# A change to a kernel

A Trainium2 kernel in raw Bass. Each change is traced through the code before it is run; then its result is given, and at the end why.

## The inputs

The reference program's inputs, by name, type and shape:

~~~text
L0_attn_x: float32 [16, 256, 128]
L0_attn_Wq: float32 [128, 128]
L0_attn_Wk: float32 [128, 128]
L0_attn_Wv: float32 [128, 128]
L0_ffn_ln1_w: float32 [128]
L0_ffn_ln1_b: float32 [128]
L0_ffn_ln2_w: float32 [128]
L0_ffn_ln2_b: float32 [128]
L0_ffn_w_qkv: float32 [128, 384]
L0_ffn_b_qkv: float32 [384]
L0_ffn_w_o: float32 [128, 128]
L0_ffn_b_o: float32 [128]
L0_ffn_w_gate: float32 [128, 8]
L0_ffn_w1: float32 [8, 128, 512]
L0_ffn_b1: float32 [8, 512]
L0_ffn_w2: float32 [8, 512, 128]
L0_ffn_b2: float32 [8, 128]
L1_attn_P_q: float32 [16, 128, 64]
L1_attn_P_k: float32 [16, 128, 64]
L1_attn_P_v: float32 [16, 128, 64]
L1_attn_P_o: float32 [16, 128, 64]
L1_ffn_gate_w: float32 [16, 128]
L1_ffn_w1: float32 [16, 128, 256]
L1_ffn_w2: float32 [16, 256, 128]
~~~

## The kernel

This version passes the check below. Parts that the changes do not touch are left out, as marked.

~~~python
from contextlib import ExitStack
import concourse.bass as bass
from concourse import mybir
F32 = mybir.dt.float32
F32R = mybir.dt.float32r
BF16 = mybir.dt.bfloat16
I32 = mybir.dt.int32
U32 = mybir.dt.uint32
ALU = mybir.AluOpType
ACT = mybir.ActivationFunctionType
AX = mybir.AxisListType
ds = bass.ds
# ... lines 13 to 28 stand in the diff
""".split()
def build(nc, A, out):
    B, S, D = A["L0_attn_x"].shape
    NT = B * S // P
    QT = S // P
    HEADS = 16
    HD = D // HEADS
    GROUPS = 4
    UNITS = 8
    SCALE = 1.0 / float(HD) ** 0.5
    JOBS = 2 * B
    DK = A["L1_attn_P_q"].shape[2]
    DV = A["L1_attn_P_v"].shape[2]
    E0, _, F0 = A["L0_ffn_w1"].shape
    E1, _, F1 = A["L1_ffn_w1"].shape
    TOP = 2
    SLOTS = 256
    STEPS0 = NT * P * TOP // SLOTS + E0
    CAP = int(1.25 * NT * P * TOP / E1)
    CT = CAP // P
# ... lines 49 to 54 stand in the diff
    with ExitStack() as ctx:
        def sb(name, shape, dt=F32, into=ctx):
            return into.enter_context(nc.sbuf_tensor(name, shape, dt))
# ... lines 58 to 62 left out
        e_stored = [s["e_stored0"], s["e_stored1"]]
# ... lines 64 to 66 left out
        X = sb("X", [P, NT, D])
        XN = sb("XN", [P, NT, D])
        YN = sb("YN", [P, NT, D])
        HB = sb("HB", [P, NT, D])
        stats = sb("stats", [P, NT, 6])
        st = sb("st", [P, 6, NT])
        ident = sb("ident", [P, P])
        identb = sb("identb", [P, P], BF16)
        ones = sb("ones", [P, P])
        before = sb("before", [P, P])
# ... lines 77 to 79 left out
        lnw = sb("lnw", [P, 4])
# ... lines 81 to 83 left out
        wqkv = [sb(f"wqkv{a}", [P, 3, D]) for a in range(2)]
        b1T = sb("b1T", [P, E0 * F0 // P])
        b2all = sb("b2all", [P, E0, D])
        wg = [sb("wg0", [P, E0]), sb("wg1", [P, E1])]
        AH = sb("AH", [P, HEADS, D])
        PoT = sb("PoT", [P, HEADS // 2, D])
        Pv = sb("Pv", [P, HEADS * DV])
        xs = [sb(f"xs{a}", [P, QT, D]) for a in range(2)]
        xT = [sb(f"xT{a}", [P, S]) for a in range(2)]
        revi = sb("revi", [P, E1], I32)
        rev = sb("rev", [P, E1])
        stepi = sb("stepi", [P, STEPS0], I32)
        stepf = sb("stepf", [P, STEPS0])
        dumpi = sb("dumpi", [P, NT, TOP], I32)
        dump = sb("dump", [P, NT, TOP])
        capi = sb("capi", [P, E1], I32)
        capb = sb("capb", [P, E1])
# ... lines 101 to 108 left out
        cnti = sb("cnti", [P, E0], I32)
        emapf = sb("emapf", [P, STEPS0])
        emap = sb("emap", [P, STEPS0], I32)
        def expert_buffers(into):
# ... lines 113 to 123 stand in the diff
            PqT = sb("PqT", [P, HEADS // 2, D], F32, early)
            PkT = sb("PkT", [P, HEADS // 2, D], F32, early)
        with ExitStack() as routing:
            LG = sb("LG", [P, NT, E1], F32, routing)
            OH = sb("OH", [P, TOP, NT, E1], F32, routing)
            RK = sb("RK", [P, NT, E1], F32, routing)
            TA = sb("TA", [P, NT, E1], F32, routing)
# ... lines 131 to 139 stand in the diff
            va = [sb(f"va{j}", [P, QT, HEADS, 32], F32, first) for j in range(4)]
            negm = [sb(f"negm{a}", [P, QT, HEADS], F32, first) for a in range(2)]
            mT = [sb(f"mT{a}", [HEADS, S], F32R, first) for a in range(2)]
            probs = sb("probs", [P, 2, 4, S], F32, first)
# ... lines 144 to 159 left out
        ps = ctx.enter_context(nc.psum_tensor("ps", [P, 8, 512], F32))
        ps_s, ps_t, ps_pv, ps_m = ps[:, 0:2, :], ps[:, 2:4, :], ps[:, 4:6, :], ps[:, 6:8, :]
        def flat(ap):
            return ap.rearrange("p a d -> p (a d)")
        block = ctx.enter_context(nc.Block())
        @block.sync
        def _(sp):
# ... lines 167 to 173 stand in the diff
                      for i, n in enumerate(("L0_ffn_ln1_w", "L0_ffn_ln1_b", "L0_ffn_ln2_w", "L0_ffn_ln2_b"))]
            loads += [(bqk[:, t:t + 1], A["L0_ffn_b_qkv"][t * D:(t + 1) * D].rearrange("(e a) -> e a", a=1)) for t in range(2)]
            loads += [(bv[:, :], A["L0_ffn_b_qkv"][2 * D:3 * D].rearrange("(a e) -> a e", a=1).broadcast_to([P, D])),
                      (bo[:, :], A["L0_ffn_b_o"].rearrange("(a e) -> a e", a=1).broadcast_to([P, D])),
                      (b2all[:, :, :], A["L0_ffn_b2"].rearrange("(a e) d -> a e d", a=1).broadcast_to([P, E0, D])),
                      (b1raw[:, :], A["L0_ffn_b1"].rearrange("e (f p) -> (e f) p", p=P)),
                      (wg[0][:, :], A["L0_ffn_w_gate"]), (wg1raw[:, :], A["L1_ffn_gate_w"])]
# ... lines 181 to 189 stand in the diff
                for c in range(0, n, 2048):
                    sp.dma_start(v[:, c:c + 2048], zeros[:, :]).then_inc(s["tables_zeroed"], 16)
            def stage(pas, q, j):
                q, j = q + j // 4, j % 4
                pas = pas if not isinstance(q, int) else q // (JOBS // 8)
                src = (YN, XN)[pas]
                if not isinstance(q, int) or 4 * q + j >= 2:
                    sp.wait_ge(s["xt_turned"], 4 * q + j - 1)
                sp.dma_start(xs[j % 2][:, :, :], src[:, ds(8 * q + 2 * j - 2 * B * pas, 2), :]).then_inc(xs_staged[j], 16)
# ... lines 199 to 205 left out
            def send_m(q, j):
                q, j = q + j // 4, j % 4
                sp.wait_ge(s["m_copied"], 4 * q + j + 1)
                for g in range(GROUPS):
                    sp.dma_start(rows[j][31:P:32, g, 0, :].bitcast(F32), mT[j % 2][4 * g:4 * g + 4, :].bitcast(F32)).then_inc(m_sent[j], 16)
            def job(pas, q, j, more=4):
                send_m(q, j + 1)
                if more >= 4:
# ... lines 214 to 220 stand in the diff
            send_rows(0, 0)
            stage(0, 0, 2)
            send_rows(0, 1)
# ... lines 224 to 229 stand in the diff
                job(pas, q0, 0)
                with sp.Fori(q0, q0 + half_q - 2) as q:
                    for j in range(1, 5):
# ... lines 233 to 238 left out
            sp.wait_ge(s["scattered"], 16 * NT * TOP)
            sp.wait_ge(s["weights_ready"], 1)
            def load_x(i, p):
                sp.dma_start(ex[p]["x"][:, 0:2, :], xg[0][ds(i * SLOTS, SLOTS), :].rearrange("(k p) d -> p k d", p=P)).then_inc(x_in[p], 16)
            def load_up(e, p):
                sp.dma_start(ex[p]["w1"][:, :], A["L0_ffn_w1"][ds(e, 1), :, :].rearrange("a d f -> d (a f)")).then_inc(up_in[p], 16)
            def load_down(e, p):
                sp.dma_start(ex[p]["w2"][:, :, :], A["L0_ffn_w2"][ds(e, 1), :, :].rearrange("a (f p) d -> p (a f) d", p=P)).then_inc(down_in[p], 16)
# ... lines 247 to 256 left out
            def next_loads(i, p, up=True, x=True, down=True):
                if up:
                    e = expert_of(i + 2)
                    sp.wait_ge(s["e_hidden"], i + 1)
# ... lines 261 to 268 left out
            sp.wait_ge(s["e_hidden"], 1)
            load_x(2, 0)
            load_up(e, 0)
            sp.wait_ge(s["e_turned"], 2)
            load_x(3, 1)
            with sp.Fori(0, STEPS0 // 2 - 2) as h:
                for p in (1, 0):
                    next_loads(2 * h + 2 - p, p)
            next_loads(STEPS0 - 3, 1, x=False)
# ... lines 278 to 283 stand in the diff
            def stage1(b, p):
                if not isinstance(b, int):
                    sp.wait_ge(s["u_ready"], 5 * b - 9)
                sp.dma_start(xs[p][:, :, :], XN[:, ds(2 * b, 2), :]).then_inc(xs_staged[p], 16)
# ... lines 288 to 292 left out
            sp.wait_ge(s["scattered"], 32 * NT * TOP)
            sp.wait_ge(s["weights_ready"], 2)
            def load_tokens(e, p):
                sp.dma_start(ex[p]["x"][:, :, :], xg[1][ds(e * CAP, CAP), :].rearrange("(k p) d -> p k d", p=P)).then_inc(x_in[p], 16)
            def load_w1(e, p):
                sp.dma_start(ex[p]["w1"][:, 0:F1], A["L1_ffn_w1"][ds(e, 1), :, :].rearrange("a d f -> d (a f)")).then_inc(up_in[p], 16)
            def load_w2(e, p):
                sp.dma_start(ex[p]["w2"][:, 0:F1 // P, :], A["L1_ffn_w2"][ds(e, 1), :, :].rearrange("a (f p) d -> p (a f) d", p=P)).then_inc(down_in[p], 16)
            def store_expert(e, p):
                sp.wait_ge(s["e_added"], STEPS0 + e + 1)
# ... lines 303 to 327 left out
        def _(pool):
# ... lines 329 to 378 left out
            def diagonal(n, p):
# ... lines 380 to 385 left out
                pool.tensor_tensor(DG[p][:, 1], EX1[p][:, :, P:2 * P], eye, ALU.mult).then_inc(s["diag_masked"], 1)
# ... lines 387 to 393 left out
            for p in range(2):
                pool.wait_ge(e_stored[p], 16 * (STEPS0 // 2 + E1 // 2))
# ... lines 396 to 401 left out
                    m += 1
            for m in range(m, TOP * NT):
# ... lines 404 to 424 stand in the diff
                    act.wait_ge(s["pv_done"], 8 * n + u - 1)
                act.activation(probs[:, u % 2, :, :], ps_t.rearrange("p b (g q) -> p (b g) q", g=2), ACT.Exp,
                               scale=SCALE).then_inc(s["exp_done"], 1)
            def experts():
                def gelu0(i, p):
                    e = act.value_load(emap[0:1, ds(i, 1)], min_val=0, max_val=E0 - 1)
                    act.wait_ge(s["e_hidden"], i + 1)
                    if not isinstance(i, int) or i >= 2:
                        act.wait_ge(s["e_out"], i - 1)
# ... lines 434 to 436 left out
                    last.then_inc(s["e_gelu"], 1)
# ... lines 438 to 443 left out
            def attention(pas):
# ... lines 445 to 448 left out
                def job(n, first=False, new=False):
# ... lines 450 to 456 left out
                    act.activation(ctxT[:, :, :], ps_pv.rearrange("p b (c q) -> p (b c) q", c=2), ACT.Copy).then_inc(s["ct_copied"], 1)
# ... lines 458 to 470 left out
                if pas == 0:
                    copy_o(last3[-1])
# ... lines 473 to 489 stand in the diff
            def copy_u(b, g):
                if not (isinstance(b, int) and b == 0 and g < 2):
                    act.wait_ge(s["s1_ready"], 4 * b + g - 1)
                act.wait_ge(s["u_ready"], 5 * b + g + 2)
                act.activation(U[g % 2][:, :, :], ps_s.rearrange("p b (c q) -> p (b c) q", c=2), ACT.Copy).then_inc(s["u_copied"], 1)
# ... lines 495 to 508 left out
            def ahead(b, g):
                copy_u(b + (g + 2) // 4, (g + 2) % 4)
            def sequence(b, p, last=False):
                if not (isinstance(b, int) and b < 2):
                    act.wait_ge(s["share_ready"], b - 1)
                for g in range(4):
                    exps1(b, g, p)
# ... lines 516 to 524 stand in the diff
            sequence(1, 1)
            sequence(2, 0)
# ... lines 527 to 535 stand in the diff
            sequence(B - 1, 1, last=True)
        @block.vector
        def _(dve):
            steps = [0]
            def then(ins):
                steps[0] += 1
                ins.then_inc(s["dve_step"], 1)
# ... lines 543 to 582 stand in the diff
                n0 = 4 * q0
                def turn(n, p, pas=pas):
                    dve.wait_ge(s["xt_turned"], n + 1)
                    if pas == 1:
                        dve.tensor_copy(xT[p][:, :], ps_m[:, 1, 0:S]).then_inc(s["xt_copied"], 1)
                    else:
                        dve.tensor_scalar(xT[p][:, :], ps_m[:, 1, 0:S], lnw[:, 0:1], lnw[:, 1:2], ALU.mult, ALU.add).then_inc(s["xt_copied"], 1)
                def split(n, j, t, pas=pas):
# ... lines 591 to 593 left out
                    src = ps_m[:, 1, t * S:(t + 1) * S]
                    if pas == 1:
                        dve.tensor_copy(nat[p][:, hi, :], src).then_inc(s["qk_split"], 1)
                        dve.wait_ge(s["qk_split"], 4 * n + 2 * t + 1)
                        dve.tensor_tensor(nat[p][:, lo, :], src, nat[p][:, hi, :].bitcast(F32), ALU.subtract).then_inc(s["qk_split"], 1)
                    else:
                        dve.tensor_scalar(nat[p][:, hi, :], src, bqk[:, t:t + 1], None, ALU.add).then_inc(s["qk_split"], 1)
                        dve.wait_ge(s["qk_split"], 4 * n + 2 * t + 1)
                        dve.scalar_tensor_tensor(out=nat[p][:, lo, :], in0=src, scalar=bqk[:, t:t + 1], in1=nat[p][:, hi, :].bitcast(F32),
                                                 op0=ALU.add, op1=ALU.subtract).then_inc(s["qk_split"], 1)
                def keep_v(n, j, pas=pas):
                    vsrc = ps_m[:, 0, S:2 * S].rearrange("p (k h e) -> p k h e", k=QT, h=HEADS)
                    for k in range(QT):
                        if pas == 1:
# ... lines 608 to 618 stand in the diff
                def normalise(n):
                    dve.wait_ge(s["ct_turned"], n + 1)
                    dve.reciprocal(rec[:, :], ps_m.rearrange("p b (k r) -> p (b k) r", r=32)[:, :, HD]).then_inc(s["rec_done"], 1)
                    dve.wait_ge(s["rec_done"], n + 1)
                    for k in range(QT):
# ... lines 624 to 626 left out
                        for c in range(2):
                            dve.tensor_tensor(ok[:, c], wk[:, c, :, :, 0:HD], rk[:, c].unsqueeze(3).broadcast_to([P, 4, 2, HD]),
                                              ALU.mult).then_inc(s["o_ready"], 1)
                def add(n):
                    if pas == 0:
                        dve.wait_ge(s["wo_done"], n + 1)
                        h = HB[:, ds(2 * n, 2), :]
                        dve.tensor_tensor(h, ps_m[:, 0, S:2 * S].rearrange("p (k d) -> p k d", k=QT), h, ALU.add).then_inc(s["h_added"], 1)
# ... lines 635 to 637 left out
                    else:
                        dve.wait_ge(s["o_ready"], 4 * n + 4)
                        x = X[:, ds(2 * n - 2 * B, 2), :]
                        dve.tensor_tensor(x, x, o[:, :, :], ALU.add).then_inc(s["x_added"], 1)
                        dve.wait_ge(s["x_added"], n - B + 1)
                if pas == 0:
                    for j in range(3):
                        turn(j, j % 2)
# ... lines 646 to 654 stand in the diff
                    n, p = 4 * q + j, j % 2
                    of = pas if not isinstance(n, int) else (n + 3) // (JOBS // 2)
                    for u in range(UNITS):
# ... lines 658 to 721 left out
            def combine(l, half, parity):
# ... lines 723 to 725 left out
                for n in range(4):
# ... lines 727 to 731 left out
                    dve.scalar_tensor_tensor(out=x, in0=got[4 * parity + n][:, :], scalar=tw[:, k, ds(2 * h + t, 1)], in1=x,
                                             op0=ALU.mult, op1=ALU.add).then_inc(s["combined"], 1)
                    if k and l == 0:
                        dve.wait_ge(s["combined"], 4 * h + n + 1)
# ... lines 736 to 742 stand in the diff
                return ap.unsqueeze(2).broadcast_to([P, NT, E])
            def route(l):
                E = (E0, E1)[l]
                r0 = NT // 4 * l
                for n in range(NT // 4):
                    dve.wait_ge(s["rt_logits"], r0 + n + 1)
                    dve.tensor_copy(LG[:, 4 * n:4 * n + 4, 0:E], ps[:, 2 + n % 2, 0:4 * E].rearrange("p (k e) -> p k e", k=4)).then_inc(s["rt_kept"], 1)
                dve.wait_ge(s["rt_kept"], r0 + NT // 4)
                if l == 1:
                    dve.tensor_copy(tmp[:, 0, :], LG[:, :, 0]).then_inc(s["odds_ready"], 1)
            def ranking(l):
                E = (E0, E1)[l]
# ... lines 755 to 796 left out
                    dve.tensor_copy(b[:, 0:k, :], a[:, 0:k, :]).then_inc(s["dve_step"], 1)
# ... lines 798 to 897 left out
            route(0)
            dve.wait_ge(s["base_added"], 1)
# ... lines 900 to 906 stand in the diff
                dve.tensor_copy(xT[p][:, :], ps_s[:, 0, 0:S]).then_inc(s["u_copied"], 1)
            def maxima(b, g):
# ... lines 909 to 912 left out
                dve.tensor_reduce(nm[gp][:, 0, :], ps[:, 2, :].rearrange("p (i k) -> p i k", i=4), AX.X, ALU.max, negate=True).then_inc(s["max0_ready"], 1)
                dve.wait_ge(s["s1_ready"], n + 1)
                dve.tensor_reduce(nm[gp][:, 1, :], ps[:, 3:5, :].rearrange("p b (i k) -> p (b i) k", i=2), AX.X, ALU.max, negate=True).then_inc(s["max1_ready"], 1)
            def diagonal(b, g, p):
                n, gp = 4 * b + g, g % 2
                dve.wait_ge(s["diag_masked"], 2 * n + 2)
                dve.tensor_reduce(num[p][:, :, 4 * g:4 * g + 4], DG[gp][:, :, :, :], AX.X, ALU.add).then_inc(s["diag_summed"], 1)
            def shares(b, p):
                dve.wait_ge(s["exp1_done"], 4 * b + 4)
                dve.wait_ge(s["diag_summed"], 4 * b + 4)
                dve.reciprocal(share[p][:, :, :], den[p][:, :, :]).then_inc(s["rec_done"], 1)
                dve.wait_ge(s["rec_done"], JOBS + b + 1)
                dve.tensor_tensor(share[p][:, :, :], share[p][:, :, :], num[p][:, :, :], ALU.mult).then_inc(s["share_ready"], 1)
# ... lines 926 to 1013 left out
        def _(pe):
            pe.wait_ge(s["ident_ready"], 1)
            pe.wait_ge(s["w_loaded"], 16 * W_LOADS)
            for t in range(3):
                pe.transpose(ps_pv[:, 0, t * D:(t + 1) * D], wraw[:, t, :], ident[:, :])
# ... lines 1019 to 1039 stand in the diff
                def turn_x(q, j):
                    q, j = q + j // 4, j % 4
                    pe.wait_ge(xs_staged[j], 16 * q + 16)
# ... lines 1043 to 1045 left out
                def project(q, j):
                    w = wqkv[1 - (pas if not isinstance(q, int) else (4 * q + j) // (JOBS // 2))]
                    pe.wait_ge(s["xt_copied"], 4 * q + j + 1)
                    for t in range(2):
                        pe.matmul(ps_m[:, 1, t * S:(t + 1) * S], w[:, t, :], xT[j % 2][:, :], start=True, stop=True)
# ... lines 1051 to 1064 stand in the diff
                    pe.wait_ge(s["s_reduced"], 8 * n + 8)
                    for k in range(QT):
                        last = pe.transpose(ps_m[0:HEADS, 0, S + k * P:S + (k + 1) * P], negm[p][:, k, :], ident[:, :])
# ... lines 1068 to 1078 left out
                def values(n, j, u):
                    c, ip, kt = u // 4, u // 2 % 2, u % 2
                    pe.wait_ge(s["exp_done"], 8 * n + u + 1)
                    for x in range(4):
                        di, dg = x // 2, x % 2
# ... lines 1084 to 1145 left out
                if pas == 0:
# ... lines 1147 to 1149 left out
                        turn_x(0, j)
                        project(0, j)
                    projected(3)
# ... lines 1153 to 1163 stand in the diff
                with pe.Fori(q0, last) as q:
                    for j in range(1, 5):
                        job(q, j, 3)
                n = 4 * last + 1
                if pas:
                    pe.wait_ge(s["ct_copied"], n)
                    pe.wait_ge(s["s_reduced"], 8 * n + 16)
# ... lines 1171 to 1173 left out
                    pe.wait_ge(s["e_added"], STEPS0)
# ... lines 1175 to 1229 left out
            def route(l):
                E = (E0, E1)[l]
                r0 = NT // 4 * l
# ... lines 1233 to 1252 stand in the diff
                pe.wait_ge(s["sums_ready"], 2 * l + 1)
                chosen = RK[:, :, 0:(E0, E1)[l]]
                pe.matmul(inside_at, before[:, :], chosen, start=True, stop=True)
# ... lines 1256 to 1258 left out
            pe.wait_ge(s["h_added"], B)
            pe.wait_ge(s["consts_made"], 9)
# ... lines 1261 to 1266 stand in the diff
                    pe.wait_ge(s["u_copied"], 5 * b)
                pe.wait_ge(xs_staged[p], 16 * (JOBS // 4) + 16 * h + 16)
# ... lines 1269 to 1276 left out
            def scores1(b, g, p):
# ... lines 1278 to 1282 left out
                pe.matmul(ps[:, 2, :], identb[:, :], tri0[:, :, :], start=False, stop=True).then_inc(s["s0_ready"], 1)
# ... lines 1284 to 1307 left out
            def experts1():
                half = STEPS0 // 2
                def turn_e(e, p, h):
# ... lines 1311 to 1313 left out
                    last.then_inc(s["e_turned"], 1)
                def hidden1(e, p, h):
                    pe.wait_ge(up_in[p], 16 * half + 16 * h + 16)
                    pe.wait_ge(s["e_copied"], STEPS0 + e + 1)
                    pe.wait_ge(s["e_gelu"], STEPS0 + e)
                    for f in range(F1 // P):
# ... lines 1320 to 1325 stand in the diff
                    pe.wait_ge(s["e_gelu"], STEPS0 + e + 1)
                    pe.wait_ge(s["e_added"], STEPS0 + e)
                    act_of = ex[p]["g"][:, :, :].rearrange("p (f c) n -> p f (c n)", c=2)
# ... lines 1329 to 1332 left out
                    last.then_inc(s["e_out"], 1)
# ... lines 1334 to 1412 left out
~~~

## The check

Each version is built for the chip and then run in the instruction-level simulator with its race detector on. The run must end, and the outputs must be finite and agree with the reference within bounds. A version can fail by a data race, a semaphore race, a deadlock, NaN or inf, wrong values, a read of memory that it has not written, or a refusal by the build. The simulator fills memory that was never written with NaN and refuses most reads of bytes that still belong to an earlier tile.

## Change 1, to the kernel above

~~~diff
--- before.py
+++ after.py
@@ -13,16 +13,17 @@
 P = 128
 EPS = 1e-5
 NEVER = -1e38
+ROW_BANKS = (0, 1, 4)
 W_LOADS = 17
 SEMAPHORES = """
-x_loaded w_loaded p_loaded moe_w_loaded ident_zero ident_ready consts_made zero_ready tables_zeroed dve_step
+x_first x_loaded w_loaded p_loaded moe_w_loaded ident_zero ident_ready consts_made zero_ready tables_zeroed dve_step
 stats_taken spread_ready root_ready xn_ready yn_ready hb_ready
 w_turned w_turned_copied pq_turned pq_copied pk_turned pk_copied a_made a_copied po_turned po_copied b1_turned b1_copied
 xt_turned xt_copied qkv_done qk_split v_copied
 s_ready s_reduced m_turned m_copied st_ready exp_done pv_done ct_copied ct_turned rec_done o_ready
 ot_turned ot_copied wo_done h_added x_added rows_init
 rt_turned rt_copied rt_logits rt_kept odds_ready sums_ready sums_kept slots_ready weights_ready
-scattered x_in0 x_in1 up_in0 up_in1 down_in0 down_in1 e_turned e_copied e_hidden e_gelu e_out e_added e_stored0 e_stored1
+scattered x_in0 x_in1 up_in0 up_in1 down_in0 down_in1 e_turned e_copied e_half e_hidden e_gelu e_out e_added e_stored0 e_stored1
 combined base_added
 u_ready u_copied s0_ready s1_ready max0_ready max1_ready exp0_done exp1_done diag_masked diag_summed
 share_ready v1_ready o1_ready o1_turned o1_copied y_ready y_added out_sent
@@ -49,6 +50,7 @@
     ROWS0 = STEPS0 * SLOTS
     ROWS1 = E1 * CAP
     HALF = CAP // 2
+    FIRST = 8
     RANKED = 3
     BEFORE = 11
     assert S == 256 and D == P and CAP % P == 0 and F0 == 512 and F1 == 256 and ROWS0 % P == 0
@@ -113,11 +115,13 @@
             return [dict(x=sb(f"ex{p}", [P, CT, D], F32, into), w1=sb(f"ew1{p}", [P, F0], F32, into),
                          w2=sb(f"ew2{p}", [P, F0 // P, D], F32, into), xT=sb(f"exT{p}", [P, CAP], F32, into),
                          y=sb(f"ey{p}", [P, CT, D], F32, into)) for p in range(2)]
+        got = [sb(f"got{k}", [P, D]) for k in range(8)]
         with ExitStack() as early:
             zeros = sb("zeros", [P, 2048], F32, early)
             wraw = sb("wraw", [P, 3, D], F32, early)
             b1raw = sb("b1raw", [E0 * F0 // P, P], F32, early)
             wg1raw = sb("wg1raw", [E1, D], F32, early)
+        with ExitStack() as early:
             praw = sb("praw", [P, HEADS, DK], F32, early)
             kraw = sb("kraw", [P, HEADS, DK], F32, early)
             oraw = sb("oraw", [P, HEADS, DV], F32, early)
@@ -131,9 +135,8 @@
             TB = sb("TB", [P, NT, E1], F32, routing)
             inside = sb("inside", [P, NT, E1], F32, routing)
             total = sb("total", [P, NT, E1], F32, routing)
-            rT = [sb(f"rT{p}", [P, 4 * P], F32, routing) for p in range(2)]
+            rT = [sb(f"rT{p}", [P, 4 * P], F32, routing) for p in range(3)]
         ex = expert_buffers(ctx)
-        got = [sb(f"got{k}", [P, D]) for k in range(8)]
         with ExitStack() as first:
             nat = [sb(f"nat{a}", [P, 4, S], F32R, first) for a in range(2)]
             rows = [sb(f"rows{j}", [P, GROUPS, 2, S], F32R, first) for j in range(4)]
@@ -167,7 +170,7 @@
             xv = A["L0_attn_x"].rearrange("b (q p) d -> p (b q) d", p=P)
             step = NT // 4
             for i in range(4):
-                sp.dma_start(X[:, i * step:(i + 1) * step, :], xv[:, i * step:(i + 1) * step, :]).then_inc(s["x_loaded"], 16)
+                sp.dma_start(X[:, i * step:(i + 1) * step, :], xv[:, i * step:(i + 1) * step, :]).then_inc(s["x_loaded" if i else "x_first"], 16)
             loads = [(wraw[:, i, :], A[n]) for i, n in enumerate(("L0_attn_Wq", "L0_attn_Wk", "L0_attn_Wv"))]
             loads += [(wqkv[1][:, :, :], A["L0_ffn_w_qkv"].rearrange("d (t e) -> d t e", t=3)), (wo[:, :], A["L0_ffn_w_o"])]
             loads += [(lnw[:, i:i + 1], A[n].rearrange("(d a) -> d a", a=1))
@@ -181,9 +184,6 @@
             for dst, src in loads:
                 sp.dma_start(dst, src).then_inc(s["w_loaded"], 16)
             assert len(loads) == W_LOADS
-            for dst, n in ((praw, "L1_attn_P_q"), (kraw, "L1_attn_P_k"), (oraw, "L1_attn_P_o")):
-                sp.dma_start(dst[:, :, :], A[n].rearrange("h d k -> d h k")).then_inc(s["p_loaded"], 16)
-            sp.dma_start(Pv[:, :].rearrange("d (h v) -> d h v", h=HEADS), A["L1_attn_P_v"].rearrange("h d v -> d h v")).then_inc(s["p_loaded"], 16)
             sp.wait_ge(s["zero_ready"], 1)
             for table, n in ((xg[0], ROWS0), (xg[1], ROWS1)):
                 v = table[0:n, :].rearrange("(p r) c -> p (r c)", p=P)
@@ -214,7 +214,7 @@
                     stage(pas, q, j + 4)
                 if more >= 3:
                     send_rows(q, j + 3)
-            sp.wait_ge(s["yn_ready"], NT)
+            sp.wait_ge(s["yn_ready"], FIRST)
             stage(0, 0, 0)
             stage(0, 0, 1)
             sp.wait_ge(s["rows_init"], 12)
@@ -224,6 +224,7 @@
             stage(0, 0, 3)
             send_rows(0, 2)
             send_m(0, 0)
+            sp.wait_ge(s["yn_ready"], NT)
             half_q = JOBS // 8
             for pas in range(2):
                 q0 = half_q * pas
@@ -278,6 +279,11 @@
             next_loads(STEPS0 - 2, 0, up=False, x=False)
             store_step(STEPS0 - 2, 0)
             store_step(STEPS0 - 1, 1)
+            for p in range(2):
+                sp.wait_ge(e_stored[p], 16 * (STEPS0 // 2))
+            for dst, n in ((praw, "L1_attn_P_q"), (kraw, "L1_attn_P_k"), (oraw, "L1_attn_P_o")):
+                sp.dma_start(dst[:, :, :], A[n].rearrange("h d k -> d h k")).then_inc(s["p_loaded"], 16)
+            sp.dma_start(Pv[:, :].rearrange("d (h v) -> d h v", h=HEADS), A["L1_attn_P_v"].rearrange("h d v -> d h v")).then_inc(s["p_loaded"], 16)
             for j, more in ((5, 2), (6, 1)):
                 job(1, JOBS // 4 - 2, j, more)
             sp.wait_ge(s["xn_ready"], 2 * NT)
@@ -404,21 +410,15 @@
                 gather(1, m)
         @block.scalar
         def _(act):
-            def root(r):
+            def root(r, a=0, b=NT):
                 act.wait_ge(s["spread_ready"], r + 1)
-                act.activation(st[:, 4, :], st[:, 3, :], ACT.Sqrt).then_inc(s["root_ready"], 1)
+                act.activation(st[:, 4, a:b], st[:, 3, a:b], ACT.Sqrt).then_inc(s["root_ready"], 1)
             act.wait_ge(s["ident_ready"], 1)
             act.activation(identb[:, :], ident[:, :], ACT.Copy).then_inc(s["consts_made"], 1)
-            root(0)
-            root(1)
-            act.wait_ge(s["pq_turned"], 1)
-            act.activation(PqT[:, :, :], ps_s.rearrange("p b (c d) -> p (b c) d", d=D), ACT.Copy).then_inc(s["pq_copied"], 1)
-            act.wait_ge(s["pk_turned"], 1)
-            act.activation(PkT[:, :, :], ps_t.rearrange("p b (c d) -> p (b c) d", d=D), ACT.Copy).then_inc(s["pk_copied"], 1)
-            act.wait_ge(s["po_turned"], 1)
-            act.activation(PoT[:, :, :], ps_m.rearrange("p b (c d) -> p (b c) d", d=D), ACT.Copy).then_inc(s["po_copied"], 1)
-            act.wait_ge(s["a_made"], 1)
-            act.activation(AH[:, :, :].rearrange("p (c a) d -> p a c d", a=2), ps[:, 0:4, :].rearrange("p (a b) (c d) -> p a (b c) d", a=2, d=D), ACT.Copy, scale=float(DK) ** 0.5).then_inc(s["a_copied"], 1)
+            root(0, 0, FIRST)
+            root(1, 0, FIRST)
+            root(2, FIRST, NT)
+            root(3, FIRST, NT)
             def exps(n, u, skip=False):
                 act.wait_ge(s["st_ready"], 8 * n + u + 1)
                 if not skip:
@@ -473,17 +473,25 @@
             def route(l):
                 for n in range(NT // 4):
                     act.wait_ge(s["rt_turned"], NT // 4 * l + n + 1)
-                    if n >= 2:
-                        act.wait_ge(s["rt_logits"], NT // 4 * l + n - 1)
+                    if n >= 3:
+                        act.wait_ge(s["rt_logits"], NT // 4 * l + n - 2)
                     if l == 0:
-                        act.activation(rT[n % 2][:, :], ps[:, n % 2, :], ACT.Identity, scale=lnw[:, 2:3], bias=lnw[:, 3:4]).then_inc(s["rt_copied"], 1)
+                        act.activation(rT[n % 3][:, :], ps[:, ROW_BANKS[n % 3], :], ACT.Identity, scale=lnw[:, 2:3], bias=lnw[:, 3:4]).then_inc(s["rt_copied"], 1)
                     else:
-                        act.activation(rT[n % 2][:, :], ps[:, n % 2, :], ACT.Copy).then_inc(s["rt_copied"], 1)
+                        act.activation(rT[n % 3][:, :], ps[:, ROW_BANKS[n % 3], :], ACT.Copy).then_inc(s["rt_copied"], 1)
             attention(0)
-            root(2)
+            root(4)
             route(0)
             attention(1)
-            root(3)
+            act.wait_ge(s["pq_turned"], 1)
+            act.activation(PqT[:, :, :], ps_s.rearrange("p b (c d) -> p (b c) d", d=D), ACT.Copy).then_inc(s["pq_copied"], 1)
+            act.wait_ge(s["pk_turned"], 1)
+            act.activation(PkT[:, :, :], ps_t.rearrange("p b (c d) -> p (b c) d", d=D), ACT.Copy).then_inc(s["pk_copied"], 1)
+            act.wait_ge(s["po_turned"], 1)
+            act.activation(PoT[:, :, :], ps_m.rearrange("p b (c d) -> p (b c) d", d=D), ACT.Copy).then_inc(s["po_copied"], 1)
+            act.wait_ge(s["a_made"], 1)
+            act.activation(AH[:, :, :].rearrange("p (c a) d -> p a c d", a=2), ps[:, 0:4, :].rearrange("p (a b) (c d) -> p a (b c) d", a=2, d=D), ACT.Copy, scale=float(DK) ** 0.5).then_inc(s["a_copied"], 1)
+            root(5)
             route(1)
             act.wait_ge(s["odds_ready"], 3)
             act.activation(TA[:, :, :], LG[:, :, :], ACT.Exp, scale=-1.0).then_inc(s["odds_ready"], 1)
@@ -516,9 +524,14 @@
                     if not (last and g >= 2):
                         ahead(b, g)
             def gelu1(e, p):
-                act.wait_ge(s["e_hidden"], STEPS0 + e + 1)
                 act.wait_ge(s["e_out"], STEPS0 + e - 1)
-                act.activation(ex[p]["g"][:, :, :], ps[:, 2:6, 0:HALF], ACT.Gelu).then_inc(s["e_gelu"], 1)
+                for f in range(F1 // P):
+                    if f:
+                        act.wait_ge(s["e_hidden"], STEPS0 + e + 1)
+                    else:
+                        act.wait_ge(s["e_half"], e + 1)
+                    last = act.activation(ex[p]["g"][:, 2 * f:2 * f + 2, :], ps[:, 2 + 2 * f:4 + 2 * f, 0:HALF], ACT.Gelu)
+                last.then_inc(s["e_gelu"], 1)
             copy_u(0, 0)
             copy_u(0, 1)
             sequence(0, 0)
@@ -527,9 +540,8 @@
             with act.Fori(1, BEFORE // 2) as h:
                 for p in (1, 0):
                     sequence(2 * h + 2 - p, p)
-            with act.Fori(0, E1 // 2) as h:
-                for p in range(2):
-                    gelu1(2 * h + p, p)
+            for e in range(E1):
+                gelu1(e, e % 2)
             with act.Fori(BEFORE // 2, B // 2 - 1) as h:
                 for p in (1, 0):
                     sequence(2 * h + 2 - p, p)
@@ -543,40 +555,44 @@
                 dve.wait_ge(s["dve_step"], steps[0])
             def take_stats(src, t):
                 dve.bn_stats(flat(stats[:, ds(t, 1), :]), flat(src[:, ds(t, 1), :])).then_inc(s["stats_taken"], 1)
-            def layer_norm(r, src, dst, ready, done, taken=False):
-                if not taken:
-                    with dve.Fori(0, NT // 8) as h:
-                        for k in range(8):
-                            take_stats(src, 8 * h + k)
-                dve.wait_ge(s["stats_taken"], NT * (r + 1))
-                me, mo, ve, vo = (stats[:, :, k] for k in (1, 4, 2, 5))
-                dve.tensor_tensor(st[:, 0, :], me, mo, ALU.add).then_inc(s["dve_step"], 1)
-                dve.tensor_tensor(st[:, 1, :], me, mo, ALU.subtract).then_inc(s["dve_step"], 1)
+            def layer_norm(r, src, dst, ready, done, taken, a=0, b=NT, stats_too=False):
+                if stats_too:
+                    for t in range(a, b):
+                        dve.bn_stats(stats[:, t, :], src[:, t, :]).then_inc(s["stats_taken"], 1)
+                dve.wait_ge(s["stats_taken"], taken)
+                me, mo, ve, vo = (stats[:, a:b, k] for k in (1, 4, 2, 5))
+                mean, dif, var, spread, deviation, over = (st[:, k, a:b] for k in range(6))
+                dve.tensor_tensor(mean, me, mo, ALU.add).then_inc(s["dve_step"], 1)
+                dve.tensor_tensor(dif, me, mo, ALU.subtract).then_inc(s["dve_step"], 1)
                 steps[0] += 2
-                then(dve.tensor_tensor(st[:, 2, :], ve, vo, ALU.add))
-                then(dve.tensor_scalar(st[:, 0, :], st[:, 0, :], 0.5, None, ALU.mult))
-                then(dve.scalar_tensor_tensor(out=st[:, 1, :], in0=st[:, 1, :], scalar=0.25, in1=st[:, 1, :], op0=ALU.mult, op1=ALU.mult))
-                then(dve.scalar_tensor_tensor(out=st[:, 2, :], in0=st[:, 2, :], scalar=1.0 / D, in1=st[:, 1, :], op0=ALU.mult, op1=ALU.add))
-                dve.tensor_scalar(st[:, 3, :], st[:, 2, :], EPS, None, ALU.add).then_inc(s["spread_ready"], 1)
+                then(dve.tensor_tensor(var, ve, vo, ALU.add))
+                then(dve.tensor_scalar(mean, mean, 0.5, None, ALU.mult))
+                then(dve.scalar_tensor_tensor(out=dif, in0=dif, scalar=0.25, in1=dif, op0=ALU.mult, op1=ALU.mult))
+                then(dve.scalar_tensor_tensor(out=var, in0=var, scalar=1.0 / D, in1=dif, op0=ALU.mult, op1=ALU.add))
+                dve.tensor_scalar(spread, var, EPS, None, ALU.add).then_inc(s["spread_ready"], 1)
+                for t in range(a, b, 8):
+                    mean_of = st[:, 0, t:t + 8].unsqueeze(2).broadcast_to([P, 8, D])
+                    dve.tensor_tensor(dst[:, t:t + 8, :], src[:, t:t + 8, :], mean_of, ALU.subtract).then_inc(s["dve_step"], 1)
+                    steps[0] += 1
+                dve.wait_ge(s["dve_step"], steps[0])
                 dve.wait_ge(s["root_ready"], r + 1)
-                then(dve.reciprocal(st[:, 5, :], st[:, 4, :]))
-                with dve.Fori(0, NT // 8) as h:
-                    for k in range(8):
-                        t = 8 * h + k
-                        dve.tensor_scalar(flat(dst[:, ds(t, 1), :]), flat(src[:, ds(t, 1), :]), st[:, 0, ds(t, 1)], st[:, 5, ds(t, 1)],
-                                          ALU.subtract, ALU.mult).then_inc(s[ready], 1)
+                then(dve.reciprocal(over, deviation))
+                for t in range(a, b, 8):
+                    over_of = st[:, 5, t:t + 8].unsqueeze(2).broadcast_to([P, 8, D])
+                    dve.tensor_tensor(dst[:, t:t + 8, :], dst[:, t:t + 8, :], over_of, ALU.mult).then_inc(s[ready], 8)
                 dve.wait_ge(s[ready], done)
-            dve.wait_ge(s["x_loaded"], 64)
-            layer_norm(0, X, XN, "xn_ready", NT)
-            layer_norm(1, XN, YN, "yn_ready", NT)
+            dve.wait_ge(s["x_first"], 16)
+            layer_norm(0, X, XN, "xn_ready", FIRST, FIRST, 0, FIRST, stats_too=True)
+            layer_norm(1, XN, YN, "yn_ready", FIRST, 2 * FIRST, 0, FIRST, stats_too=True)
             dve.wait_ge(s["w_loaded"], 16 * W_LOADS)
-            dve.wait_ge(s["w_turned"], 1)
-            dve.tensor_copy(wqkv[0][:, :, :], ps_pv[:, 0, 0:3 * D].rearrange("p (t e) -> p t e", t=3)).then_inc(s["w_turned_copied"], 1)
-            dve.tensor_copy(wg[1][:, :], ps_pv[:, 1, 0:E1]).then_inc(s["w_turned_copied"], 1)
-            dve.tensor_copy(b1T[:, :], ps_pv[:, 1, E1:E1 + E0 * F0 // P]).then_inc(s["w_turned_copied"], 1)
-            dve.wait_ge(s["consts_made"], 9)
-            for dst, src in ((rev[:, :], revi[:, :]), (stepf[:, :], stepi[:, :]), (dump[:, :, :], dumpi[:, :, :]), (capb[:, :], capi[:, :])):
-                then(dve.tensor_copy(dst, src))
+            def set_up():
+                dve.wait_ge(s["w_turned"], 1)
+                dve.tensor_copy(wqkv[0][:, :, :], ps_pv[:, 0, 0:3 * D].rearrange("p (t e) -> p t e", t=3)).then_inc(s["w_turned_copied"], 1)
+                dve.tensor_copy(wg[1][:, :], ps_pv[:, 1, 0:E1]).then_inc(s["w_turned_copied"], 1)
+                dve.tensor_copy(b1T[:, :], ps_pv[:, 1, E1:E1 + E0 * F0 // P]).then_inc(s["w_turned_copied"], 1)
+                dve.wait_ge(s["consts_made"], 9)
+                for dst, src in ((rev[:, :], revi[:, :]), (stepf[:, :], stepi[:, :]), (dump[:, :, :], dumpi[:, :, :]), (capb[:, :], capi[:, :])):
+                    then(dve.tensor_copy(dst, src))
             dve.wait_ge(s["rows_init"], 12)
             def attention(pas):
                 q0 = JOBS // 8 * pas
@@ -608,11 +624,11 @@
                             dve.tensor_copy(va[j % 4][:, k, :, 0:HD], vsrc[:, k]).then_inc(s["v_copied"], 1)
                         else:
                             dve.tensor_tensor(va[j % 4][:, k, :, 0:HD], vsrc[:, k], bv[:, :].rearrange("p (h e) -> p h e", h=HEADS), ALU.add).then_inc(s["v_copied"], 1)
-                def reduce(n, p, u):
+                def reduce(n, p, u, src=ps_s):
                     c, ip, sq = u // 4, u // 2 % 2, u % 2
                     dve.wait_ge(s["s_ready"], 8 * n + u + 1)
                     dve.tensor_reduce(negm[p][:, sq, :].rearrange("p (g i) -> p i g", i=4)[:, 2 * ip:2 * ip + 2, 2 * c:2 * c + 2],
-                                      ps_s.rearrange("p b (g k) -> p b g k", g=2), AX.X, ALU.max, negate=True).then_inc(s["s_reduced"], 1)
+                                      src.rearrange("p b (g k) -> p b g k", g=2), AX.X, ALU.max, negate=True).then_inc(s["s_reduced"], 1)
                 def copy_m(n, p):
                     dve.wait_ge(s["m_turned"], n + 1)
                     dve.tensor_copy(mT[p][:, :], ps_m[0:HEADS, 0, S:2 * S]).then_inc(s["m_copied"], 1)
@@ -646,9 +662,14 @@
                         split(j, j, 0)
                         split(j, j, 1)
                         keep_v(j, j)
+                        if j == 1:
+                            dve.wait_ge(s["x_loaded"], 48)
+                            layer_norm(2, X, XN, "xn_ready", NT, NT + FIRST, FIRST, NT, stats_too=True)
+                    layer_norm(3, XN, YN, "yn_ready", NT, 2 * NT, FIRST, NT, stats_too=True)
+                    set_up()
                     for j in range(2):
                         for u in range(UNITS):
-                            reduce(j, j, u)
+                            reduce(j, j, u, (ps_s, ps_t)[u % 2])
                         if j == 0:
                             copy_m(0, 0)
                 def job(q, j, more, first=False, chain=None, steps_each=0):
@@ -736,7 +757,7 @@
                         take_stats(X, 2 * h + t)
             attention(0)
             dve.wait_ge(s["h_added"], B)
-            layer_norm(2, HB, YN, "yn_ready", 2 * NT, taken=True)
+            layer_norm(4, HB, YN, "yn_ready", 2 * NT, 3 * NT)
             def all_tiles(ap):
                 return ap.unsqueeze(1).broadcast_to([P, NT, ap.shape[-1]])
             def all_experts(ap, E):
@@ -900,7 +921,7 @@
             attention(1)
             for h in range(12, NT // 2):
                 combine(0, h // 2, h % 2)
-            layer_norm(3, X, XN, "xn_ready", 2 * NT, taken=True)
+            layer_norm(5, X, XN, "xn_ready", 2 * NT, 4 * NT)
             route(1)
             def turn_l1(b, p):
                 dve.wait_ge(s["u_ready"], 5 * b + 1)
@@ -1019,21 +1040,6 @@
             pe.transpose(ps_pv[:, 1, 0:E1], wg1raw[:, :], ident[0:E1, 0:E1])
             nb = E0 * F0 // P
             pe.transpose(ps_pv[:, 1, E1:E1 + nb], b1raw[:, :], ident[0:nb, 0:nb]).then_inc(s["w_turned"], 1)
-            pe.wait_ge(s["p_loaded"], 64)
-            for raw, bank, ready in ((praw, 0, "pq_turned"), (kraw, 2, "pk_turned"), (oraw, 6, "po_turned")):
-                for c in range(HEADS // 2):
-                    last = pe.transpose(ps[:, bank + c // 4, (c % 4) * D:(c % 4 + 1) * D], raw[:, 2 * c:2 * c + 2, :].rearrange("p a k -> p (a k)"), ident[:, :])
-                last.then_inc(s[ready], 1)
-            pe.wait_ge(s["pq_copied"], 1)
-            pe.wait_ge(s["pk_copied"], 1)
-            for h in range(HEADS):
-                r = slice(DK * (h % 2), DK * (h % 2) + DK)
-                c = 8 * (h % 2) + h // 2
-                last = pe.matmul(ps[:, c // 4, (c % 4) * D:(c % 4 + 1) * D], PkT[r, h // 2, :], PqT[r, h // 2, :], start=True, stop=True)
-            last.then_inc(s["a_made"], 1)
-            pe.wait_ge(s["w_turned_copied"], 3)
-            pe.wait_ge(s["po_copied"], 1)
-            pe.wait_ge(s["a_copied"], 1)
             def attention(pas):
                 q0 = JOBS // 8 * pas
                 n0 = 4 * q0
@@ -1051,14 +1057,14 @@
                     for k in range(QT):
                         last = pe.matmul(ps_m[:, 0, S + k * P:S + (k + 1) * P], xT[j % 2][:, k * P:(k + 1) * P], w[:, 2, :], start=True, stop=True)
                     last.then_inc(s["qkv_done"], 1)
-                def scores(n, j, u):
+                def scores(n, j, u, dst=ps_s, ahead=0):
                     c, ip, sq = u // 4, u // 2 % 2, u % 2
-                    if not (isinstance(n, int) and n == 0 and u == 0):
-                        pe.wait_ge(s["s_reduced"], 8 * n + u)
+                    if not isinstance(n, int) or 8 * n + u > ahead:
+                        pe.wait_ge(s["s_reduced"], 8 * n + u - ahead)
                     for dg in range(2):
                         for di in range(2):
                             r = slice(32 * (2 * ip + di), 32 * (2 * ip + di) + 31)
-                            last = pe.matmul(ps_s[:, di, dg * S:(dg + 1) * S], rows[j][r, 2 * c + dg, 0, sq * P:(sq + 1) * P],
+                            last = pe.matmul(dst[:, di, dg * S:(dg + 1) * S], rows[j][r, 2 * c + dg, 0, sq * P:(sq + 1) * P],
                                              rows[j][r, 2 * c + dg, 1, :], start=True, stop=True)
                     last.then_inc(s["s_ready"], 1)
                 def turn_m(n, p):
@@ -1153,11 +1159,14 @@
                     for j in range(2):
                         pe.wait_ge(rows_sent[j], 256)
                         for u in range(UNITS):
-                            scores(j, j, u)
+                            scores(j, j, u, (ps_s, ps_t)[u % 2], ahead=1)
                         if j == 0:
                             turn_m(0, 0)
                 last = q0 + JOBS // 8 - 1
                 pe.wait_ge(s["m_copied"], n0 + 1)
+                if pas == 0:
+                    pe.wait_ge(s["s_reduced"], 2 * UNITS)
+                    pe.wait_ge(s["w_turned_copied"], 3)
                 job(q0, 0, 3, True)
                 if pas:
                     pe.wait_ge(s["sums_kept"], 1)
@@ -1233,20 +1242,21 @@
                 src, ready = ((YN, "yn_ready"), (XN, "xn_ready"))[l]
                 def turn_rows(n):
                     pe.wait_ge(s[ready], NT + 4 * n + 4)
-                    if n >= 2:
-                        pe.wait_ge(s["rt_copied"], r0 + n - 1)
+                    if n >= 3:
+                        pe.wait_ge(s["rt_copied"], r0 + n - 2)
                     for k in range(4):
-                        last = pe.transpose(ps[:, n % 2, k * P:(k + 1) * P], src[:, 4 * n + k, :], ident[:, :])
+                        last = pe.transpose(ps[:, ROW_BANKS[n % 3], k * P:(k + 1) * P], src[:, 4 * n + k, :], ident[:, :])
                     last.then_inc(s["rt_turned"], 1)
-                turn_rows(0)
+                for n in range(2):
+                    turn_rows(n)
                 for n in range(NT // 4):
-                    if n + 1 < NT // 4:
-                        turn_rows(n + 1)
+                    if n + 2 < NT // 4:
+                        turn_rows(n + 2)
                     pe.wait_ge(s["rt_copied"], r0 + n + 1)
                     if n >= 2:
                         pe.wait_ge(s["rt_kept"], r0 + n - 1)
                     for k in range(4):
-                        last = pe.matmul(ps[:, 2 + n % 2, k * E:(k + 1) * E], rT[n % 2][:, k * P:(k + 1) * P], wg[l][:, :], start=True, stop=True)
+                        last = pe.matmul(ps[:, 2 + n % 2, k * E:(k + 1) * E], rT[n % 3][:, k * P:(k + 1) * P], wg[l][:, :], start=True, stop=True)
                     last.then_inc(s["rt_logits"], 1)
                 pe.wait_ge(s["rt_kept"], r0 + NT // 4)
             def sums(l, inside_at, total_at):
@@ -1261,6 +1271,20 @@
             route(0)
             attention(1)
             pe.wait_ge(s["x_added"], B)
+            pe.wait_ge(s["p_loaded"], 64)
+            for raw, bank, ready in ((praw, 0, "pq_turned"), (kraw, 2, "pk_turned"), (oraw, 6, "po_turned")):
+                for c in range(HEADS // 2):
+                    last = pe.transpose(ps[:, bank + c // 4, (c % 4) * D:(c % 4 + 1) * D], raw[:, 2 * c:2 * c + 2, :].rearrange("p a k -> p (a k)"), ident[:, :])
+                last.then_inc(s[ready], 1)
+            pe.wait_ge(s["pq_copied"], 1)
+            pe.wait_ge(s["pk_copied"], 1)
+            for h in range(HEADS):
+                r = slice(DK * (h % 2), DK * (h % 2) + DK)
+                c = 8 * (h % 2) + h // 2
+                last = pe.matmul(ps[:, c // 4, (c % 4) * D:(c % 4 + 1) * D], PkT[r, h // 2, :], PqT[r, h // 2, :], start=True, stop=True)
+            last.then_inc(s["a_made"], 1)
+            pe.wait_ge(s["po_copied"], 1)
+            pe.wait_ge(s["a_copied"], 1)
             route(1)
             def turn_x1(b, p, h):
                 if not (isinstance(b, int) and b == 0):
@@ -1320,6 +1344,8 @@
                         for c in range(2):
                             last = pe.matmul(ps[:, 2 + 2 * f + c, 0:HALF], ex[p]["w1"][:, f * P:(f + 1) * P], ex[p]["xT"][:, c * HALF:(c + 1) * HALF],
                                              start=True, stop=True)
+                        if f < F1 // P - 1:
+                            last.then_inc(s["e_half"], 1)
                     last.then_inc(s["e_hidden"], 1)
                 def result1(e, p, h):
                     pe.wait_ge(down_in[p], 16 * half + 16 * h + 16)
~~~

### Trace

**Step 1. The hunks in order.**
- Names: `ROW_BANKS = (0, 1, 4)`, `FIRST = 8`; semaphores `x_first`, `e_half`.
- SBUF: `got` moves before `early`. `praw`…`PkT` get a second scope at the same base. `rT` goes from 2 to 3.
- SP: load 0 of X raises `x_first`. The P loads move behind the layer-0 stores. The first wait on `yn_ready` becomes 8, with an NT wait later.
- ACT: `root` on slices, numbered 0 to 5. The P copies move after `attention(1)`. `route` uses three banks. `gelu1` is halved and unrolled.
- DVE: `layer_norm` is rewritten and split into 8 tiles and the rest. `set_up` moves into `attention(0)`. The prologue `reduce` alternates `ps_s`/`ps_t`.
- PE: the P block moves after `x_added`. Scores run one ahead. There are three row banks. `hidden1` raises `e_half`.

**Step 2. Sizes.** S=256, D=128, F0=512, F1=256. With NT=32 (B=16) and E1=16, CAP=640 and CT=5, so CAP is a multiple of 128 and HALF=320 fits a bank. `step = NT // 4` is 8 tiles, so `x_first` covers exactly tiles 0 to 7, which is what FIRST needs. The other three loads give 48, and `dve.wait_ge(s["x_loaded"], 48)` is the full total. Whether an unseen line still waits for 64 cannot be read here; the printed waits agree.

**Step 3. Overlaid SBUF.** Is anything live under the second `early`? From one base after `got`: praw, kraw, oraw, PqT, PkT are 4096 bytes each, 20480. `ex` per parity is 2560+2048+2048+2560+2560 = 11776, twice 23552. So the P buffers lie inside `ex` and miss `nat` and `rows`; jobs 5 and 6 still need `rows`. Routing is 2048·6+4096 = 16384, plus three `rT` of 2048 = 22528, also inside `ex`. `got` is 4096 and moves from behind `ex` to before it, so `first` keeps its start.

**Step 4. P loads over expert buffers.** The loads come after `sp.wait_ge(e_stored[p], 16 * (STEPS0 // 2))` for both parities, after the last `store_step`. A stored y follows its add, hence that step's matmuls and weight loads. The first later writers over this area are `LG` and `rT`. `LG` waits for `rt_logits`, which PE raises only after `a_copied`. ACT writes `rT` after its own `a_made` wait, so PkT and PqT have been read. Layer-1 expert loads need `weights_ready` 2.

**Step 5. Semaphores of `layer_norm`.** `stats_taken`: call 0 gives 8, call 1 gives 16, call 2 adds 24 for 40 = NT+FIRST, call 3 gives 64 = 2·NT. The attention passes and the layer-0 combines then lead to 96 and 128, the same totals as before. `xn_ready` goes 8, 32, then 64, and `yn_ready` likewise, each instruction adding 8. Route's wait NT+4 is met at NT+8, after tiles 0 to 7. ACT roots 0 to 5 meet `spread_ready` 1 to 6 in DVE's call order. The overview page of the Trainium skill lists compute semaphores as stepping by 1; whether the builder refuses `then_inc(s[ready], 8)` is not stated. No printed check refuses it, so it remains a small risk.

**Step 6. Data inside `layer_norm`.** `dst` is written by the subtracts; then `dve.wait_ge(s["dve_step"], steps[0])` counts every one before the in-place multiply reads it. `over` passes through `then`. The next call writes `st` only after `dve.wait_ge(s[ready], done)`, and its Sqrt source was read before `root_ready`. The broadcast operands are step-0 SBUF reads on the free axis, legal for VectorE. The arithmetic is unchanged: subtract the mean, multiply by the reciprocal.

**Step 7. Can start-up deadlock?** SP passes `yn_ready` 8 and stages tiles 0 to 7 (q=0, j=0..3). PE turns and projects jobs 0 and 1 before DVE, at j=1, runs call 2, which needs three X loads and root(2). ACT has roots 2 and 3 before `attention(0)`. `send_rows(0, 2)` waits until DVE splits j=2; `send_m(0, 0)` waits for `copy_m`, after call 3 and `set_up`. `set_up` needs `w_turned`, the first PE work, and `consts_made` 9. Tiles 8 onward are staged from `job(pas, q0, 0)` on, behind `yn_ready` NT. DVE waits `rows_init` 12 before the attention, now ahead of `yn_ready` NT. Pool's order is left out; no printed line makes its initialisation depend on NT.

**Step 8. `set_up` moved.** `wqkv[0]` is used first by pass 1; pass 0 takes `wqkv[1]`, straight from DMA under `w_loaded`. Transposes occupy banks 4 and 5; the prologue prints no use of `ps_pv`, and PE waits `w_turned_copied` 3 before the first `job`.

**Step 9. Scores one ahead.** With k=8n+u: k=0 to `ps_s`, k=1 to `ps_t`, neither waiting. k=2 waits `s_reduced` 1, so reduction 0 has left `ps_s`. k=7 waits 6. `turn_m(0)` waits 8. k=8 goes to `ps_s`, k=15 to `ps_t` after 14. PE then waits 16 before `job`, so `ps_t` is free for the exponent scores. DVE picks the same buffer by `u % 2`.

**Step 10. Route with three banks.** Turns 0, 1, 2 go to banks 0, 1, 4. Turn 3 waits `rt_copied` r0+1, so copy 0 has left bank 0. Turn 7 (bank 1) waits r0+5, copy 4. ACT copy 3 waits `rt_logits` r0+1 before reusing `rT[0]`. Logit n waits copy n, and logits stay in banks 2 and 3. Is bank 4 free? Route 0 waits on `yn_ready`, which follows `h_added` B, so pass 0's context was copied. Route 1 follows `x_added` B. PE has waited for every copy before going on.

**Step 11. P block at the end of pass 1.** `x_added` B follows the last normalise, so banks 6 and 7 are read; the last scores and exponents feed that result, so 0 to 3 are free. The products wait `pq_copied` and `pk_copied` before rewriting 0 to 3, and `a_copied` precedes `turn_rows(0)`. DVE's call 5 waits for root(5), behind the ACT copies, but PE's block needs nothing from call 5. No cycle.

**Step 12. `gelu1`.** `e_half` rises once per expert, at f=0, so e+1 is the right count. ACT reads banks 2 and 3 while PE fills 4 and 5, which are different banks, so the PSUM page's collision rule is not met. `hidden1` for the next expert waits `e_gelu`, raised by the second half; ScalarE's queue is strict FIFO. The wait on `e_out` STEPS0+e−1 still guards reuse of `g`.

**Step 13. Weighing.** No printed line leads to a fault. Residual doubts are the increment of 8, Pool's unseen order, and unseen waits on `x_loaded`. The riskiest new access is the P load over the expert buffers, closed by `sp.wait_ge(e_stored[p], 16 * (STEPS0 // 2))`. The forecast is that the version passes.

Verdict before the run: it passes the check (chance of passing: 80 in 100).

### Result

The version passed the check.

## Why change 1 passed

A near version read memory that it had not written, or went out of bounds:

~~~text
RuntimeError: Attempt to read data for sbuf tensor got6 (id: 91) accessed memory that's potentially conflicting with
  - PqT (line 59, 
~~~

From that version to this one (the hunks that bear on the fault; 4 others are left out):

~~~diff
--- before.py
+++ after.py
@@ -116,4 +116,5 @@
                          w2=sb(f"ew2{p}", [P, F0 // P, D], F32, into), xT=sb(f"exT{p}", [P, CAP], F32, into),
                          y=sb(f"ey{p}", [P, CT, D], F32, into)) for p in range(2)]
+        got = [sb(f"got{k}", [P, D]) for k in range(8)]
         with ExitStack() as early:
             zeros = sb("zeros", [P, 2048], F32, early)
@@ -121,4 +122,5 @@
             b1raw = sb("b1raw", [E0 * F0 // P, P], F32, early)
             wg1raw = sb("wg1raw", [E1, D], F32, early)
+        with ExitStack() as early:
             praw = sb("praw", [P, HEADS, DK], F32, early)
             kraw = sb("kraw", [P, HEADS, DK], F32, early)
@@ -134,7 +136,6 @@
             inside = sb("inside", [P, NT, E1], F32, routing)
             total = sb("total", [P, NT, E1], F32, routing)
-            rT = [sb(f"rT{p}", [P, 4 * P], F32, routing) for p in range(4)]
+            rT = [sb(f"rT{p}", [P, 4 * P], F32, routing) for p in range(3)]
         ex = expert_buffers(ctx)
-        got = [sb(f"got{k}", [P, D]) for k in range(8)]
         with ExitStack() as first:
             nat = [sb(f"nat{a}", [P, 4, S], F32R, first) for a in range(2)]
~~~

The riskiest access is the late write of the P buffers over bytes that other tensors own. The P block now runs after `pe.wait_ge(s["x_added"], B)`, while DVE still has `for h in range(12, NT // 2): combine(0, h // 2, h % 2)` to run, which reads `got`. Nothing printed orders these combines before ACT's write of `PqT`.

In the near version `early` held 10752 bytes of start-up buffers before the P ones, so `PqT` covered 23040 to 27136. With `ex` taking 23552, `got` began there and `got6` lay at 26624 to 27136, inside `PqT`. The message names exactly that pair; that a layer-0 combine made the read is likely, since the message is cut. In the passing kernel before change 1 the same overlap was harmless: the P block ran at start-up, ahead of the attention.

This version allocates `got` in front of `early`, so `got` shares no bytes with `PqT`. The second `with ExitStack() as early:` restarts the P buffers at the base, and their 20480 bytes stay within `ex`. Three `rT` make routing 22528, also within; four would reach 24576, past 23552. The loads over `ex` wait for `e_stored` on both parities. The rule, that most reads of bytes taken by another tensor as the old one are refused, is the check's, and the message shows it for `got6`.

On a chip. No chip run of this version is shown, and a pass in the simulator leaves that open.

The trace in hindsight. The forecast was right. Step 3 decided it: the P buffers at 20480 and routing at 22528 fit the 23552 of `ex`, and `got` moves in front; step 4 adds the `e_stored` wait. Step 3 noted the move of `got` only for keeping the start of `first`; it never asked whether `combine` still reads `got` while `PqT` is written, which is the fault of the near version. The result settles, for the check, the increment of 8 in step 5 and the doubts about Pool's order and unseen `x_loaded` waits. Step 7's claim that `send_rows(0, 2)` waits for the split of j=2 rests on left-out lines.

To carry over. When a set-up block moves later in a kernel with overlaid SBUF scopes, compute the byte range of each of its buffers and check every tensor in that range for reads still to come, on every engine.
